# A change to a kernel

A Trainium2 kernel in raw Bass. Each change is traced through the code before it is run; then its result is given, and at the end why.

## The inputs

The reference program's inputs, by name, type and shape:

~~~text
L0_attn_x: float32 [16, 1024, 256]
L0_attn_W_qkv: float32 [256, 768]
L0_attn_b_qkv: float32 [768]
L0_attn_W_proj: float32 [256, 256]
L0_attn_b_proj: float32 [256]
L0_ffn_W_r: float32 [256, 256]
L0_ffn_W_k: float32 [256, 256]
L0_ffn_W_v: float32 [256, 256]
L0_ffn_mu_r: float32 [256]
L0_ffn_mu_k: float32 [256]
~~~

## The kernel

This version passes the check below.

~~~python
from contextlib import ExitStack
import numpy as np
import concourse.bass as bass
import concourse.mybir as mybir
F32 = mybir.dt.float32
BF16 = mybir.dt.bfloat16
ALU = mybir.AluOpType
ACT = mybir.ActivationFunctionType
P = 128
B, T, C = 16, 1024, 256
H, HS = 16, 16
EPS = 1e-5
CC = C // P
TT = T // P
CH = 256
CT = CH // P
NCH = T // CH
G = 4
NG = H // G
QC = 512
NQC = T // QC
KQ = QC // P
TERMS_Q = (0, 0, 0, 1, 1, 2)
TERMS_K = (0, 1, 2, 0, 1, 0)
NT = len(TERMS_Q)
KR = NT * HS
NP = 3
VW = HS + 1
VPAD = 32 - VW
NEG = -1e30
SCALE = HS ** -0.5
class Event:
    def __init__(self, sem, value, time=0.0):
        self.sem, self.value, self.time = sem, value, time
class Counter:
    def __init__(self, sem):
        self.sem, self.value, self.time = sem, 0, 0.0
    def bump(self, by, time):
        self.value += by
        self.time = time
        return Event(self, self.value, time)
    def now(self):
        return Event(self, self.value, self.time)
class Queue:
    def __init__(self, fixed, per, hop):
        self.ops, self.reached = [], {}
        self.fixed, self.per, self.hop, self.time = fixed, per, hop, 0.0
    def wait(self, *events):
        for e in events:
            if e is not None:
                self.time = max(self.time, e.time)
                if self.reached.get(e.sem, 0) < e.value:
                    self.reached[e.sem] = e.value
                    self.ops.append(lambda eng, s=e.sem.sem, v=e.value: eng.wait_ge(s, v))
    def do(self, make, after=(), sig=None, by=1, size=512):
        self.wait(*after)
        self.time += self.fixed + self.per * size
        if sig is None:
            self.ops.append(make)
            return None
        self.ops.append(lambda eng, s=sig.sem: make(eng).then_inc(s, by))
        return sig.bump(by, self.time + self.hop)
    def play(self, eng):
        for op in self.ops:
            op(eng)
class Chunk:
    running = None
    def __init__(self, steps):
        self.steps, self.need, self.count, self.over = steps, 0.0, 0, False
    def advance(self):
        outer, Chunk.running = Chunk.running, self
        try:
            event = next(self.steps)
            self.need = event.time if event is not None else 0.0
            self.count += 1
        except StopIteration:
            self.over = True
        Chunk.running = outer
class Work:
    def __init__(self, chunks, lag, start=0, stop=0, steps=0):
        self.chunks, self.lag, self.open = [Chunk(c) for c in chunks], lag, len(chunks)
        self.start, self.stop, self.steps = start, stop, steps
    @property
    def done(self):
        return sum(c.count for c in self.chunks)
    def candidates(self):
        ahead = None
        for c in self.chunks[:self.open]:
            if ahead is not None and not ahead.over and ahead.count - c.count < self.lag:
                return
            if not c.over:
                yield c
            ahead = c
    def step(self, now=None):
        while True:
            c = min(self.candidates(), key=lambda c: c.need, default=None)
            if c is None or now is not None and c.need > now:
                return False
            c.advance()
            if not c.over:
                return True
    def need(self):
        return min([c.need for c in self.candidates()], default=0.0)
    def finish(self):
        while self.step():
            pass
    def due(self, at):
        return max(0, min(self.steps, -(-self.steps * (at + 1 - self.start) // (self.stop - self.start))))
def macaron(nc, x, w_r, w_k, w_v, mu_r, mu_k, w_qk, b_qk, w_vv, b_v, w_p, b_p, rope_c, rope_s, out, nb=B):
    ctx = ExitStack()
    with ctx:
        def sb(name, shape, dt=F32):
            return ctx.enter_context(nc.sbuf_tensor(name, shape, dt))
        def counter(name):
            return Counter(ctx.enter_context(nc.semaphore(name)))
        NS, NM, ND = 2, 3, 2
        XR = 3
        RS = 3
        x_sb = sb("x_sb", [P, XR, TT, C])
        xt_sb = sb("xt_sb", [P, 2, CT, C])
        xn_sb = sb("xn_sb", [P, 2, CC, CH + 1])
        dif_sb = sb("dif_sb", [P, 2, CC, CH])
        carry_sb = sb("carry_sb", [P, 2, CC, 1])
        ka_sb = sb("ka_sb", [P, 2, CC, CH])
        st_sb = sb("st_sb", [P, 2, CT, 6])
        mv_sb = sb("mv_sb", [P, 2, CT, 2])
        rs_sb = sb("rs_sb", [P, 2, CT])
        mhalf_sb = sb("mhalf_sb", [P, CT])
        qb_sb = sb("qb_sb", [P, 2, 2, CH])
        sw_sb = sb("sw_sb", [P, 2, 2, CH])
        part_sb = sb("part_sb", [P, NP, 4, T], BF16)
        v_sb = sb("v_sb", [P, 2, TT, H * VW + VPAD])
        qr_sb = sb("qr_sb", [P, RS, G, T], BF16)
        kr_sb = sb("kr_sb", [P, RS, G, T], BF16)
        pt_sb = sb("pt_sb", [P, 2, G, QC])
        yt_sb = sb("yt_sb", [P, 2, QC])
        den_sb = sb("den_sb", [P, 2, G * QC // P])
        rden_sb = sb("rden_sb", [P, QC])
        yn_sb = sb("yn_sb", [P, NG, T])
        mx_sb = sb("mx_sb", [P, 2, 2, G * TT])
        mres_sb = sb("mres_sb", [P, 2, G * TT])
        mp_sb = sb("mp_sb", [P, 2, NP, G * TT], BF16)
        mt_sb = sb("mt_sb", [P, 2, P], BF16)
        wr_sb = sb("wr_sb", [P, CC, C])
        wk_sb = sb("wk_sb", [P, CC, C])
        wv_sb = sb("wv_sb", [P, CC, C])
        wqk_sb = sb("wqk_sb", [P, CC, 2 * C])
        wvv_sb = sb("wvv_sb", [P, CC, C])
        wp_sb = sb("wp_sb", [P, NG, C])
        mur_sb = sb("mur_sb", [P, CC])
        muk_sb = sb("muk_sb", [P, CC])
        bqk_sb = sb("bqk_sb", [P, 4])
        bv_sb = sb("bv_sb", [P, C])
        cos_sb = sb("cos_sb", [P, T])
        sin_sb = sb("sin_sb", [P, T])
        mask_sb = sb("mask_sb", [P, 2, QC], BF16)
        id_sb = sb("id_sb", [P, P])
        idb_sb = sb("idb_sb", [P, P], BF16)
        ps_s = ctx.enter_context(nc.psum_tensor("ps_s", [P, NS, QC], F32))
        ps_m = ctx.enter_context(nc.psum_tensor("ps_m", [P, NM, QC], F32))
        ps_y = ctx.enter_context(nc.psum_tensor("ps_y", [P, QC], F32))
        ps_d = ctx.enter_context(nc.psum_tensor("ps_d", [P, ND, QC], F32))
        consts_ffn = counter("consts_ffn")
        consts = counter("consts")
        x_in = [[counter(f"x_in{r}_{c}") for c in range(NCH)] for r in range(XR)]
        x_out = [[counter(f"x_out{r}_{c}") for c in range(NCH)] for r in range(XR)]
        swapped = [counter("swapped_q"), counter("swapped_k")]
        rows_in = [counter(f"rows_in{r}") for r in range(RS)]
        mrows_in = [counter(f"mrows_in{r}") for r in range(RS)]
        den_out = [counter("den_out0"), counter("den_out1")]
        den_in = [counter("den_in0"), counter("den_in1")]
        pe_score = counter("pe_score")
        pe_maxs = counter("pe_maxs")
        pe_pv = counter("pe_pv")
        pe_dense = counter("pe_dense")
        act_exp = counter("act_exp")
        act_dense = counter("act_dense")
        dve_max = counter("dve_max")
        dve_dense = counter("dve_dense")
        pool_mask = counter("pool_mask")
        pool_dense = counter("pool_dense")
        setup = counter("setup")
        setup_dve = counter("setup_dve")
        pe, act, dve, pool = Queue(0.0, 1 / 2400, 0.2), Queue(0.05, 1 / 1200, 0.1), Queue(0.06, 1 / 960, 0.1), Queue(0.15, 1 / 480, 0.1)
        sp = Queue(0.65, 0.0, 1.6)
        def chunked(w):
            return w.rearrange("(c p) n -> p c n", p=P)
        ev_zero = pool.do(lambda e: e.memset(wp_sb[:, :, :], 0.0), sig=setup)
        ffn_loads = [
            (wr_sb[:, :, :], chunked(w_r)), (wk_sb[:, :, :], chunked(w_k)), (wv_sb[:, :, :], chunked(w_v)),
            (mur_sb[:, :], mu_r), (muk_sb[:, :], mu_k),
        ]
        const_loads = [
            (wqk_sb[:, :, :], chunked(w_qk)), (wvv_sb[:, :, :], chunked(w_vv)),
            (bqk_sb[:, :], b_qk),
            (bv_sb[:, :], b_v.broadcast_to([P, C])), (cos_sb[:, :], rope_c), (sin_sb[:, :], rope_s),
        ]
        def load_x(b, c):
            r = b % XR
            src = x[b].rearrange("(t p) c -> p t c", p=P)[:, c * CT:(c + 1) * CT, :]
            return sp.do(lambda e: e.dma_start(x_sb[:, r, c * CT:(c + 1) * CT, :], src),
                         after=[x_out[r][c].now()], sig=x_in[r][c], by=16)
        x_ready = {}
        for c in range(NCH):
            x_ready[0, c] = load_x(0, c)
            if c == 0:
                for dst, src in ffn_loads:
                    sp.do(lambda e, d=dst, s=src: e.dma_start(d, s), sig=consts_ffn, by=16)
        ev_ffn = consts_ffn.now()
        for dst, src in const_loads:
            sp.do(lambda e, d=dst, s=src: e.dma_start(d, s), sig=consts, by=16)
        sp.wait(ev_zero)
        for g in range(NG):
            for j in range(G):
                h = G * g + j
                sp.do(lambda e, g=g, j=j, h=h: e.dma_start(wp_sb[32 * j:32 * j + HS, g, :], w_p[h * HS:(h + 1) * HS, :]),
                      sig=consts, by=16)
        sp.do(lambda e: e.dma_start(wp_sb[HS:HS + 1, 0, :], b_p), sig=consts, by=16)
        ev_const = consts.now()
        for b in range(1, min(nb, XR)):
            for c in range(NCH):
                x_ready[b, c] = load_x(b, c)
        pool.do(lambda e: e.memset(id_sb[:, :], 0.0), sig=setup)
        pool.do(lambda e: e.memset(idb_sb[:, :], 0.0), sig=setup)
        ev_mz = pool.do(lambda e: e.memset(mask_sb[:, :, :], 0.0), sig=setup)
        pool.wait(ev_mz)
        for t in (id_sb, idb_sb):
            pool.do(lambda e, t=t: e.affine_select(out=t[:, :], in_=t[:, :], compare_op=ALU.not_equal, fill=1.0,
                                                   base=0, pattern=[[-1, P]], channel_multiplier=1), sig=setup)
        pool.do(lambda e: e.affine_select(out=mask_sb[:, 1, QC - P:QC], in_=mask_sb[:, 1, QC - P:QC], compare_op=ALU.is_ge,
                                          fill=NEG, base=0, pattern=[[-1, P]], channel_multiplier=1), sig=setup)
        dve.do(lambda e: e.memset(rden_sb[:, :], 1.0), sig=setup_dve)
        pool.do(lambda e: e.memset(mhalf_sb[:, :], -0.5), sig=setup)
        heads = v_sb[:, :, :, 0:H * VW].rearrange("p b t (h w) -> p (b t) h w", w=VW)
        pool.do(lambda e: e.memset(heads[:, :, :, HS:VW], 1.0), sig=setup)
        ev_setup = pool.do(lambda e: e.memset(v_sb[:, :, :, H * VW:], 1.0), sig=setup)
        ev_wv = dve.do(lambda e: e.tensor_scalar(wv_sb[:, :, :], wv_sb[:, :, :], 0.25, None, ALU.mult),
                       after=[ev_ffn], sig=setup_dve)
        for q in (pe, act, dve, pool):
            q.wait(ev_ffn, ev_setup)
        pe.wait(ev_wv)
        count = {"score": 0, "maxs": 0, "tick": 0, "y": 0, "dense": 0}
        done = {}
        def last(*step):
            return done.get(step)
        def layernorm(b, c, s):
            r = b % XR
            for t in range(CT):
                ev = dve.do(lambda e, t=t: e.bn_stats(st_sb[:, s, t, :], x_sb[:, r, c * CT + t, :]),
                            after=[x_ready[b, c]], sig=dve_dense, size=256)
            for t in range(CT):
                ev_mv = dve.do(lambda e, t=t: e.bn_aggr(mv_sb[:, s, t, :], st_sb[:, s, t, :]),
                               after=[ev, last("rstd", s)], sig=dve_dense, size=16)
            yield ev_mv
            ev = pool.do(lambda e: e.tensor_scalar(rs_sb[:, s, :], mv_sb[:, s, :, 1], EPS, None, ALU.add),
                         after=[ev_mv, last("normed", s)], sig=pool_dense, size=16)
            done["rstd", s] = ev
            ev = pool.do(lambda e: e.tensor_tensor(rs_sb[:, s, :], rs_sb[:, s, :], mhalf_sb[:, :], ALU.pow),
                         after=[ev], sig=pool_dense, size=240)
            yield ev
            for t in range(CT):
                ev_xt = dve.do(lambda e, t=t: e.tensor_scalar(
                    xt_sb[:, s, t, :], x_sb[:, r, c * CT + t, :], mv_sb[:, s, t, 0:1], rs_sb[:, s, t:t + 1],
                    ALU.subtract, ALU.mult), after=[ev, last("transposed", s), last("x_added", s)], sig=dve_dense, size=256)
            done["normed", s] = ev_xt
            yield ev_xt
            return ev_xt
        READ_SLACK = 0.25
        held = {}
        def next_bank():
            count["dense"] += 1
            if count["dense"] % ND in held and len(held) < ND:
                count["dense"] += 1
            d = count["dense"] % ND
            if d in held:
                held[d].advance()
                assert d not in held
            return d
        def hold(d, ev):
            held[d] = Chunk.running
            return ev
        def read_ready():
            for chunk in list(held.values()):
                if chunk.need <= pe.time + READ_SLACK:
                    chunk.advance()
        def read(d, ev):
            done["dense_out", d] = ev
            held.pop(d, None)
        def transposed(s, ev_xt, ev_carry=None):
            d = next_bank()
            pe.wait(ev_xt, last("dense_out", d))
            for cc in range(CC):
                for t in range(CT):
                    final = (cc, t) == (CC - 1, CT - 1)
                    ev = pe.do(lambda e, d=d, cc=cc, t=t: e.transpose(
                        ps_d[:, d, cc * CH + t * P:cc * CH + (t + 1) * P], xt_sb[:, s, t, cc * P:(cc + 1) * P],
                        id_sb[:, :]), sig=pe_dense if final else None, size=P)
            done["transposed", s] = ev
            yield hold(d, ev)
            e2 = act.do(lambda e, d=d: e.activation(xn_sb[:, s, :, 1:CH + 1],
                                               by_half(ps_d[:, d, :]), ACT.Copy),
                        after=[ev, ev_carry, last("mixed", s), last("v_made", s)],
                        sig=act_dense)
            read(d, e2)
            return e2
        def product(parts, after):
            d = next_bank()
            pe.wait(*after, last("dense_out", d))
            for n, (cols, pairs) in enumerate(parts):
                for k, (l, r) in enumerate(pairs):
                    final = n == len(parts) - 1 and k == len(pairs) - 1
                    ev = pe.do(lambda e, d=d, cols=cols, l=l, r=r, k=k, m=len(pairs): e.matmul(
                        ps_d[:, d, cols], l, r, start=(k == 0), stop=(k == m - 1)), sig=pe_dense if final else None, size=4 * CH)
            return ev, d
        def halves(n):
            return slice(n * CH, (n + 1) * CH)
        def by_half(ap):
            return ap.rearrange("p (t n) -> p t n", t=CT)
        v_ready, parts_ready, y_ready, projected = {}, {}, {}, {}
        def ffn_chunk(b, c, s, finish=None):
            r = b % XR
            ev_xt = yield from layernorm(b, c, s)
            first = slice(0, 1)
            k = 0 if finish is None else 1
            if c == 0:
                ev_carry = pool.do(lambda e: e.memset(xn_sb[:, s, :, first], 0.0), after=[last("mixed", s)], sig=pool_dense)
            else:
                ev_carry = pool.do(lambda e: e.tensor_copy(xn_sb[:, s, :, first], carry_sb[:, k, :, :]),
                                   after=[last("carry_saved", k), last("mixed", s)], sig=pool_dense)
            ev_xn = yield from transposed(s, ev_xt, ev_carry)
            yield ev_xn
            done["carry_saved", k] = ev_saved = pool.do(
                lambda e: e.tensor_copy(carry_sb[:, k, :, :], xn_sb[:, s, :, CH:CH + 1]),
                after=[ev_xn, ev_carry], sig=pool_dense)
            cur, prev = xn_sb[:, s, :, 1:CH + 1], xn_sb[:, s, :, 0:CH]
            ev_d = pool.do(lambda e: e.tensor_tensor(dif_sb[:, s, :, :], cur, prev, ALU.subtract),
                           after=[ev_xn, ev_saved, last("r_made", s)], sig=pool_dense)
            yield ev_d
            for cc in range(CC):
                ev_xk = dve.do(lambda e, cc=cc: e.scalar_tensor_tensor(
                    out=ka_sb[:, s, cc, :], in0=dif_sb[:, s, cc, :], scalar=muk_sb[:, cc:cc + 1],
                    in1=xn_sb[:, s, cc, 0:CH], op0=ALU.mult, op1=ALU.add), after=[ev_d, last("kv_made", s)], sig=dve_dense, size=320)
            for cc in range(CC):
                ev_xr = dve.do(lambda e, cc=cc: e.scalar_tensor_tensor(
                    out=dif_sb[:, s, cc, :], in0=dif_sb[:, s, cc, :], scalar=mur_sb[:, cc:cc + 1],
                    in1=xn_sb[:, s, cc, 0:CH], op0=ALU.mult, op1=ALU.add), after=[ev_xk], sig=dve_dense, size=320)
            done["mixed", s] = ev_xr
            yield ev_xk
            ev, d = product([(halves(m), [(wk_sb[:, cc, m * P:(m + 1) * P], ka_sb[:, s, cc, :]) for cc in range(CC)])
                          for m in range(CC)], [ev_xk])
            yield hold(d, ev)
            ev_relu = act.do(lambda e, d=d: e.activation(ka_sb[:, s, :, :], by_half(ps_d[:, d, :]), ACT.Relu),
                             after=[ev, last("kv_made", s)], sig=act_dense)
            read(d, ev_relu)
            yield ev_relu
            ev_ka = act.do(lambda e: e.activation(ka_sb[:, s, :, :], ka_sb[:, s, :, :], ACT.Square),
                           after=[ev_relu], sig=act_dense)
            ev, d = product([(halves(t), [(dif_sb[:, s, cc, t * P:(t + 1) * P], wr_sb[:, cc, :]) for cc in range(CC)])
                          for t in range(CT)], [ev_xr])
            done["r_made", s] = ev
            yield hold(d, ev)
            ev_th = act.do(lambda e, d=d: e.activation(xt_sb[:, s, :, :], by_half(ps_d[:, d, :]), ACT.Tanh, scale=0.5),
                           after=[ev, last("transposed", s)], sig=act_dense)
            read(d, ev_th)
            yield ev_ka
            ev, d = product([(halves(t), [(ka_sb[:, s, cc, t * P:(t + 1) * P], wv_sb[:, cc, :]) for cc in range(CC)])
                          for t in range(CT)], [ev_ka])
            done["kv_made", s] = ev
            yield hold(d, ev)
            ev_u = dve.do(lambda e, d=d: e.scalar_tensor_tensor(
                out=xt_sb[:, s, :, :], in0=xt_sb[:, s, :, :], scalar=1.0, in1=by_half(ps_d[:, d, :]),
                op0=ALU.add, op1=ALU.mult), after=[ev, ev_th], sig=dve_dense)
            read(d, ev_u)
            yield ev_u
            xc = x_sb[:, r, c * CT:(c + 1) * CT, :]
            x_ready[b, c] = pool.do(lambda e: e.tensor_tensor(xc, xc, xt_sb[:, s, :, :], ALU.add),
                                    after=[ev_u, x_ready[b, c]], sig=pool_dense)
            done["x_added", s] = x_ready[b, c]
            if finish is not None:
                finish(b, c)
            yield
        FFN_STEPS = 14
        def qkv_chunk(b, c, s):
            ev_xt = yield from layernorm(b, c, s)
            ev_xn = yield from transposed(s, ev_xt)
            yield ev_xn
            biased, turned = [], []
            for n in range(2):
                ev, d = product([(halves(m), [(wqk_sb[:, cc, (2 * n + m) * P:(2 * n + m + 1) * P],
                                            xn_sb[:, s, cc, 1:CH + 1]) for cc in range(CC)]) for m in range(2)], [ev_xn])
                yield hold(d, ev)
                for m in range(2):
                    eb = act.do(lambda e, d=d, m=m, n=n: e.activation(
                        qb_sb[:, n, m, :], ps_d[:, d, halves(m)], ACT.Identity, bias=bqk_sb[:, 2 * n + m:2 * n + m + 1]),
                        after=[ev, last("low_made", n)], sig=act_dense, size=256)
                read(d, eb)
                sp.wait(eb, last("turned", n))
                for q in range(4):
                    es = sp.do(lambda e, n=n, q=q: e.dma_start(
                        sw_sb[32 * q:32 * q + 32, n, :, :], qb_sb[32 * (q ^ 1):32 * (q ^ 1) + 32, n, :, :]),
                        sig=swapped[n], by=16)
                biased.append(eb)
                turned.append(es)
                yield
            ev, d = product([(halves(t), [(xn_sb[:, s, cc, 1 + t * P:1 + (t + 1) * P], wvv_sb[:, cc, :])
                                       for cc in range(CC)]) for t in range(CT)], [ev_xn])
            done["v_made", s] = ev
            yield hold(d, ev)
            for t in range(CT):
                dst = v_sb[:, b % 2, c * CT + t, 0:H * VW].rearrange("p (h w) -> p h w", w=VW)[:, :, 0:HS]
                v_ready[b] = dve.do(lambda e, d=d, t=t, dst=dst: e.tensor_tensor(
                    dst, ps_d[:, d, halves(t)].rearrange("p (h d) -> p h d", d=HS),
                    bv_sb[:, :].rearrange("p (h d) -> p h d", d=HS), ALU.add),
                    after=[ev, last("pv", b % 2)], sig=dve_dense, size=256)
            read(d, v_ready[b])
            yield turned[0]
            cols = slice(c * CH, (c + 1) * CH)
            cos = cos_sb[:, cols].rearrange("p (o n) -> p o n", o=1).broadcast_to([P, 2, CH])
            sin = sin_sb[:, cols].rearrange("p (o n) -> p o n", o=1).broadcast_to([P, 2, CH])
            q = [qb_sb[:, n, :, :] for n in range(2)]
            w = [sw_sb[:, n, :, :] for n in range(2)]
            part = [[part_sb[:, i, 2 * n:2 * n + 2, cols] for i in range(NP)] for n in range(2)]
            ev1, ev2, ev3, ev4, ev5, ev6 = [{} for _ in range(6)]
            newest = [None]
            def turn(n):
                ev1[n] = pool.do(lambda e: e.tensor_tensor(q[n], q[n], cos, ALU.mult), after=[biased[n], turned[n]],
                                 sig=pool_dense)
                ev2[n] = dve.do(lambda e: e.tensor_tensor(w[n], w[n], sin, ALU.mult), after=[turned[n]], sig=dve_dense)
                newest[0] = ev1[n]
            def add(n):
                ev3[n] = dve.do(lambda e: e.tensor_tensor(q[n], q[n], w[n], ALU.add), after=[ev1[n], ev2[n]],
                                sig=dve_dense)
                done["turned", n] = newest[0] = ev3[n]
            def high(n):
                ev4[n] = act.do(lambda e: e.activation(part[n][0], q[n], ACT.Copy),
                                after=[ev3[n], last("all_gathered")], sig=act_dense)
                newest[0] = ev4[n]
            def rest(n):
                ev5[n] = pool.do(lambda e: e.tensor_tensor(q[n], q[n], part[n][0], ALU.subtract), after=[ev4[n]],
                                 sig=pool_dense)
                newest[0] = ev5[n]
            def middle(n):
                ev6[n] = act.do(lambda e: e.activation(part[n][1], q[n], ACT.Copy), after=[ev5[n]], sig=act_dense)
                newest[0] = ev6[n]
            def low(n):
                ev = pool.do(lambda e: e.tensor_tensor(part[n][2], q[n], part[n][1], ALU.subtract),
                             after=[ev6[n], last("all_gathered")], sig=pool_dense)
                done["low_made", n] = ev
                parts_ready[b] = parts_ready.get(b, []) + [ev4[n], ev6[n], ev]
            todo = [turn, add, high, rest, middle, low]
            for step in range(len(todo) + 1):
                if step < len(todo):
                    todo[step](0)
                if step > 0:
                    todo[step - 1](1)
                yield newest[0]
        QKV_STEPS = 18
        def proj_chunk(b, c):
            r = b % XR
            ev, d = product([(halves(t), [(yn_sb[:, g, (c * CT + t) * P:(c * CT + t + 1) * P], wp_sb[:, g, :])
                                       for g in range(NG)]) for t in range(CT)], y_ready[b])
            done["projected",] = ev
            projected[b] = projected.get(b, 0) + 1
            yield hold(d, ev)
            xc = x_sb[:, r, c * CT:(c + 1) * CT, :]
            x_ready[b, c] = dve.do(lambda e, d=d: e.tensor_tensor(xc, xc, by_half(ps_d[:, d, :]), ALU.add),
                                   after=[ev, x_ready[b, c]], sig=dve_dense)
            read(d, x_ready[b, c])
            yield
        def store(b, c):
            r = b % XR
            dst = out[b].rearrange("(t p) c -> p t c", p=P)[:, c * CT:(c + 1) * CT, :]
            sp.do(lambda e: e.dma_start(dst, x_sb[:, r, c * CT:(c + 1) * CT, :]), after=[x_ready[b, c]],
                  sig=x_out[r][c], by=16)
            if b + XR < nb:
                x_ready[b + XR, c] = load_x(b + XR, c)
        def first_ffn(b, **when):
            return Work([ffn_chunk(b, c, 0) for c in range(NCH)], FFN_STEPS, steps=NCH * FFN_STEPS, **when)
        def qkv(b, **when):
            return Work([qkv_chunk(b, c, 0) for c in range(NCH)], QKV_STEPS, steps=NCH * QKV_STEPS, **when)
        def first_chunks(b):
            def both(c):
                yield from ffn_chunk(b, c, c % 2)
                if c == 0:
                    for q in (pe, act, dve, pool):
                        q.wait(ev_const)
                yield from qkv_chunk(b, c, c % 2)
            return Work([both(c) for c in range(NCH)], (FFN_STEPS + QKV_STEPS) // 2)
        def second_ffn(b, **when):
            return Work([ffn_chunk(b, c, 1, store) for c in range(NCH)], FFN_STEPS, steps=NCH * FFN_STEPS, **when)
        def last_chunks(b, **when):
            def both(c):
                yield from proj_chunk(b, c)
                yield from ffn_chunk(b, c, c % 2, store)
            steps = PROJ_STEPS + FFN_STEPS
            return Work([both(c) for c in range(NCH)], steps // 2, steps=NCH // 2 * steps, **when)
        PROJ_STEPS = 2
        def projection(b, **when):
            return Work([proj_chunk(b, c) for c in range(NCH)], 1, steps=PROJ_STEPS * NCH, **when)
        rows_ready, mrows_ready, ev_ones = {}, {}, {}
        def gather_rows(n):
            b, g = divmod(n, NG)
            slot, m, base = n % RS, g // 2, 64 * (g % 2)
            assert len(parts_ready[b]) == 6 * NCH
            sp.wait(*parts_ready[b], last("scores", slot))
            for dst, tile, terms in ((kr_sb, 2 + m, TERMS_K), (qr_sb, m, TERMS_Q)):
                for t, part in enumerate(terms):
                    ev = sp.do(lambda e, dst=dst, tile=tile, t=t, part=part: e.dma_start(
                        dst[t * HS:(t + 1) * HS, slot, :, :], part_sb[base:base + 64, part, tile, :]),
                        sig=rows_in[slot], by=16)
                    if t % 2:
                        yield
            rows_ready[n] = ev
            if g == NG - 1:
                done["all_gathered",] = ev
        MAX_ORDER = [i for k in range(TT // 2) for i in (TT - 1 - k, k)]
        def max_units(n):
            slot, two = n % RS, n % 2
            for i in MAX_ORDER:
                for j in range(G):
                    for piece in range(i // KQ + 1):
                        u = count["maxs"] % NM
                        count["maxs"] += 1
                        k0 = piece * QC
                        width = min(QC, (i + 1) * P - k0)
                        pe.wait(rows_ready[n], last("max_taken", u))
                        ev = pe.do(lambda e, u=u, i=i, j=j, k0=k0, width=width: e.matmul(
                            ps_m[:, u, 0:width], qr_sb[0:KR, slot, j, i * P:(i + 1) * P],
                            kr_sb[0:KR, slot, j, k0:k0 + width], start=True, stop=True), sig=pe_maxs, size=width)
                        m0 = QC - width if k0 + width == (i + 1) * P else 0
                        done["max_taken", u] = dve.do(lambda e, u=u, i=i, j=j, piece=piece, width=width, m0=m0, diag=(k0 + width == (i + 1) * P): e.tensor_tensor_reduce(
                            ps_m[:, u, 0:width], ps_m[:, u, 0:width],
                            mask_sb[:, 1, m0:QC] if diag else mask_sb[:, 0, 0:width], 1.0, -3e38,
                            ALU.add, ALU.max, mx_sb[:, two, piece, j * TT + i:j * TT + i + 1]),
                            after=[ev, last("max_parts", two)], sig=dve_max, size=width)
                        yield last("max_taken", count["maxs"] % NM)
            late = [mx_sb[:, two, piece, :].rearrange("p (j i) -> p j i", i=TT)[:, :, KQ:TT] for piece in range(2)]
            e1 = dve.do(lambda e: e.tensor_tensor(late[0], late[0], late[1], ALU.max), after=[dve_max.now()], sig=dve_max)
            hi, mid, lo = (mp_sb[:, two, i, :] for i in range(NP))
            e1 = dve.do(lambda e: e.tensor_scalar(hi, mx_sb[:, two, 0, :], -1.0, None, ALU.mult),
                        after=[e1, last("max_transposed", two)], sig=dve_max)
            e1 = dve.do(lambda e: e.scalar_tensor_tensor(out=mres_sb[:, two, :], in0=mx_sb[:, two, 0, :], scalar=-1.0,
                                                         in1=hi, op0=ALU.mult, op1=ALU.subtract), after=[e1], sig=dve_max)
            done["max_parts", two] = e1
            e1 = dve.do(lambda e: e.tensor_copy(mid, mres_sb[:, two, :]), after=[e1], sig=dve_max)
            ev_mp = dve.do(lambda e: e.tensor_tensor(lo, mres_sb[:, two, :], mid, ALU.subtract), after=[e1], sig=dve_max,
                           size=320)
            yield ev_mp
            nrow = NP * G * TT
            d = next_bank()
            mt_ps = ps_d[:, d, 0:P // 2].bitcast(BF16)
            ev = pe.do(lambda e: e.transpose(mt_ps[0:nrow, :], mp_sb[:, two, :, :].rearrange("p i n -> p (i n)"),
                                             idb_sb[:, :]), after=[ev_mp, last("dense_out", d)], sig=pe_dense)
            done["max_transposed", two] = ev
            e2 = act.do(lambda e: e.activation(mt_sb[0:nrow, two, :], mt_ps[0:nrow, :], ACT.Copy),
                        after=[ev, last("max_rows", two)], sig=act_dense)
            done["dense_out", d] = e2
            mrows_ready[n] = sp.do(lambda e: e.dma_start(
                qr_sb[KR:KR + NP, slot, :, :].rearrange("o j (i q) -> o (j i) q", q=P), mt_sb[0:nrow, two, :]),
                after=[e2], sig=mrows_in[slot], by=16)
            done["max_rows", two] = mrows_ready[n]
            yield
        MAX_STEPS = G * sum(i // KQ + 1 for i in range(TT)) + 2
        def normalise(b, g, qc, ev_pv):
            k = count["y"] % 2
            count["y"] += 1
            e1 = act.do(lambda e: e.activation(yt_sb[:, k, :], ps_y[:, :], ACT.Copy),
                        after=[ev_pv, last("normalised", k)], sig=act_dense)
            done["y_out",] = e1
            spread = sp.do(lambda e: e.dma_start(den_sb[:, k, :], yt_sb[HS:HS + 32 * (G - 1) + 1:32, k, :]),
                           after=[e1, last("gathered_back", k)], sig=den_out[k], by=16)
            def later():
                yield spread
                e2 = dve.do(lambda e: e.reciprocal(den_sb[:, k, :], den_sb[:, k, :]), after=[spread], sig=dve_dense, size=100)
                back = sp.do(lambda e: e.dma_start(rden_sb[0:32 * (G - 1) + 1:32, :], den_sb[:, k, :]),
                             after=[e2, last("normalised_any")], sig=den_in[k], by=16)
                done["gathered_back", k] = back
                yield back
                e3 = dve.do(lambda e: e.stream_shuffle(rden_sb[:, :], rden_sb[:, :], [0] * 32), after=[back],
                            sig=dve_dense)
                yield e3
                assert g or qc or not b or projected[b - 1] == NCH
                e4 = pool.do(lambda e: e.tensor_tensor(yn_sb[:, g, qc * QC:(qc + 1) * QC], yt_sb[:, k, :],
                                                       rden_sb[:, :], ALU.mult), after=[e3, last("projected")],
                             sig=pool_dense)
                done["normalised", k] = done["normalised_any",] = e4
                y_ready[b] = [e4]
            return Work([later()], 1)
        def pv(tick):
            b, g, qc, kb, width, buf, ready = tick
            last_kb = KQ * (qc + 1) - 1
            pe.wait(ready, v_ready[b])
            if kb == 0:
                pe.wait(last("y_out"))
            for j in range(G):
                col = (G * g + j) * VW
                ev = pe.do(lambda e, j=j, col=col: e.matmul(
                    ps_y[32 * j:32 * j + 32, QC - width:QC], v_sb[:, b % 2, kb, col:col + 32],
                    pt_sb[:, buf, j, 0:width], start=(kb == 0), stop=(kb == last_kb)),
                    sig=pe_pv if j == G - 1 else None, size=width)
            done["pt_read", buf] = done["pv", b % 2] = ev
            if kb == last_kb:
                return normalise(b, g, qc, ev)
            return None
        def attention_tick(n, qc, kb, before, fill):
            b, g = divmod(n, NG)
            slot = n % RS
            buf = count["tick"] % 2
            count["tick"] += 1
            skip = max(0, kb - KQ * qc) * P
            width = QC - skip
            q0 = qc * QC + skip
            later = None
            for j in range(G):
                u = count["score"] % NS
                count["score"] += 1
                ev = pe.do(lambda e, j=j, u=u: e.matmul(
                    ps_s[:, u, 0:width], kr_sb[0:KR + NP, slot, j, kb * P:(kb + 1) * P],
                    qr_sb[0:KR + NP, slot, j, q0:q0 + width], start=True, stop=True),
                    after=[rows_ready[n], mrows_ready[n], ev_ones[slot], last("exp", u)], sig=pe_score, size=width)
                e2 = act.do(lambda e, j=j, u=u: e.activation(pt_sb[:, buf, j, 0:width], ps_s[:, u, 0:width],
                                                             ACT.Exp, scale=SCALE),
                            after=[ev, last("pt_read", buf)], sig=act_exp, size=width)
                done["exp", u] = e2
                fill(j, last("exp", (u + 1) % NS))
                if before is not None and (j == PV_LAST or j >= PV_AT and before[-1].time <= pe.time + PV_SLACK):
                    if j == PV_LAST:
                        fill(j, before[-1])
                    later = pv(before)
                    before = None
            done["scores", slot] = ev
            ready = e2
            if kb >= KQ * qc:
                diag = pt_sb[:, buf, :, 0:P]
                ready = pool.do(lambda e: e.affine_select(out=diag, in_=diag, compare_op=ALU.is_ge, fill=0.0, base=0,
                                                          pattern=[[0, G], [1, P]], channel_multiplier=-1),
                                after=[e2], sig=pool_mask)
            return (b, g, qc, kb, width, buf, ready), later
        first_chunks(0).finish()
        pool.wait(pool_dense.now())
        for slot in range(RS):
            ev_ones[slot] = pool.do(lambda e, slot=slot: e.memset(kr_sb[KR:KR + NP, slot, :, :], 1.0), sig=setup)
            pool.wait(ev_ones[slot])
        for n in range(2):
            Work([gather_rows(n)], 1).finish()
        Work([max_units(0)], 1).finish()
        n_groups = nb * NG
        ticks = [(qc, kb) for qc in range(NQC) for kb in range(KQ * (qc + 1))]
        NTK = len(ticks)
        PV_AT, PV_LAST = 2, 3
        PV_SLACK = 0.0
        GATHER_AT = [6, 1, 9, 6]
        PROJ_START, PROJ_STOP = 4, KQ + 1
        QKV_START, QKV_STOP = 14, 33
        assert NTK + GATHER_AT[1] < QKV_START and QKV_STOP <= 2 * NTK + GATHER_AT[2]
        SLACK, EARLY = 0.0, 16
        LATE_MAX, LATE = 10, 10
        END_START = KQ + 3
        ending_start = ((NG - 1) * NTK + END_START) * G
        before, later, gather = None, None, None
        for b in range(nb):
            streams = []
            if b > 0:
                streams.append(projection(b - 1, start=PROJ_START * G, stop=PROJ_STOP * G))
                streams.append(second_ffn(b - 1, start=7 * G,
                                          stop=(NG * NTK - 2 if b + 1 < nb else (NG - 1) * NTK) * G))
            if b + 1 == nb:
                ending = last_chunks(b, start=ending_start, stop=NG * NTK * G)
                ending.open = NCH // 2
                streams.append(ending)
            if b + 1 < nb:
                streams.append(first_ffn(b + 1, start=0, stop=(QKV_START - 1) * G))
                streams.append(qkv(b + 1, start=QKV_START * G, stop=QKV_STOP * G))
            for g in range(NG):
                n = b * NG + g
                maxima = Work([max_units(n + 1)], 1, 0, (NTK - 2) * G, MAX_STEPS) if n + 1 < n_groups else None
                for k, (qc, kb) in enumerate(ticks):
                    at = (g * NTK + k) * G
                    if at == PROJ_STOP * G and b > 0:
                        if later is not None:
                            later.finish()
                        streams[0].finish()
                    if at == QKV_START * G and b + 1 < nb:
                        gather.finish()
                        streams[-2].finish()
                    if at == QKV_STOP * G and b + 1 < nb:
                        streams[-1].finish()
                    if at == ending_start and b + 1 == nb:
                        later.finish()
                        for st in streams[:-1]:
                            st.finish()
                    if k == GATHER_AT[g] and n + 2 < n_groups:
                        gather = Work([gather_rows(n + 2)], 1)
                    def fill(p, bank, at=at, k=k):
                        if later is not None:
                            later.step(pe.time)
                        if gather is not None:
                            gather.step()
                        now = [(maxima, k * G + p)] if maxima is not None else []
                        now += [(st, at + p) for st in streams if st.start <= at + p]
                        read_ready()
                        for st, x in now:
                            while st.done < st.due(x):
                                late = LATE_MAX if st is maxima else LATE
                                if not st.step(pe.time) and not (st.due(x) - st.done > late and st.step()):
                                    break
                                read_ready()
                        while bank is not None and pe.time < bank.time:
                            ahead = [(st.need(), i, st) for i, (st, x) in enumerate(now) if st.done < st.due(x + EARLY)]
                            if not ahead or min(ahead)[0] > bank.time - SLACK or not min(ahead)[2].step():
                                break
                            read_ready()
                    if at == PROJ_START * G and b > 0 and later is not None:
                        later.finish()
                    before, nl = attention_tick(n, qc, kb, before, fill)
                    if nl is not None:
                        if later is not None:
                            later.finish()
                        later = nl
                if maxima is not None:
                    maxima.finish()
            for st in streams:
                if b + 1 < nb:
                    st.finish()
        if later is not None:
            later.finish()
        pv(before).finish()
        ending.open = NCH
        ending.finish()
        for r in range(XR):
            for c in range(NCH):
                sp.wait(x_out[r][c].now())
        block = ctx.enter_context(nc.Block())
        @block.tensor
        def _(eng):
            pe.play(eng)
        @block.scalar
        def _(eng):
            act.play(eng)
        @block.vector
        def _(eng):
            dve.play(eng)
        @block.gpsimd
        def _(eng):
            pool.play(eng)
        @block.sync
        def _(eng):
            sp.play(eng)
def rope_tables():
    pos = np.arange(T, dtype=np.float32)[:, None]
    i = np.arange(1, HS // 2 + 1, dtype=np.float32)[None]
    theta = (np.float32(1.0) / np.float32(10000.0) ** (np.float32(2.0) * (i - np.float32(1.0)) / np.float32(HS))).astype(np.float32)
    ang = (pos * theta).astype(np.float32)
    cos, sin = np.cos(ang).T, np.sin(ang).T
    signed = np.stack([-sin, sin])
    cos = np.broadcast_to(cos[None, None, :, None, :], (2, 2, HS // 2, G, T))
    signed = np.broadcast_to(signed[None, :, :, None, :], (2, 2, HS // 2, G, T))
    return (np.ascontiguousarray(cos.reshape(P, T), dtype=np.float32),
            np.ascontiguousarray(signed.reshape(P, T), dtype=np.float32))
def kernel(L0_attn_x, L0_attn_W_qkv, L0_attn_b_qkv, L0_attn_W_proj, L0_attn_b_proj, L0_ffn_W_r, L0_ffn_W_k,
           L0_ffn_W_v, L0_ffn_mu_r, L0_ffn_mu_k):
    import concourse.bacc as bacc
    from concourse.bass_utils import run_bass_kernel_spmd
    x = np.ascontiguousarray(L0_attn_x)
    w = np.asarray(L0_attn_W_qkv).reshape(C, 2, 2, G, 3, HS // 2, 2)
    bq = np.asarray(L0_attn_b_qkv).reshape(2, 2, G, 3, HS // 2, 2)
    w_qk = w[:, :, :, :, 0:2].transpose(0, 4, 1, 2, 6, 5, 3).reshape(C, 2 * C)
    b_qk = bq[:, :, :, 0:2].transpose(3, 0, 1, 5, 4, 2).reshape(4, P).T
    w_v = np.asarray(L0_attn_W_qkv).reshape(C, H, 3, HS)[:, :, 2].reshape(C, C)
    b_v = np.asarray(L0_attn_b_qkv).reshape(H, 3, HS)[:, 2].reshape(1, C)
    rope_c, rope_s = rope_tables()
    arrays = {
        "x": x,
        "w_r": np.asarray(L0_ffn_W_r).T, "w_k": np.asarray(L0_ffn_W_k).T, "w_v": np.asarray(L0_ffn_W_v).T,
        "mu_r": np.asarray(L0_ffn_mu_r).reshape(CC, P).T, "mu_k": np.asarray(L0_ffn_mu_k).reshape(CC, P).T,
        "w_qk": w_qk, "b_qk": b_qk, "w_vv": w_v, "b_v": b_v,
        "w_p": np.asarray(L0_attn_W_proj), "b_p": np.asarray(L0_attn_b_proj).reshape(1, C),
        "rope_c": rope_c, "rope_s": rope_s,
    }
    arrays = {n: np.ascontiguousarray(a) for n, a in arrays.items()}
    nc = bacc.Bacc("TRN2", target_bir_lowering=False, num_devices=1)
    aps = {n: nc.dram_tensor(n, a.shape, mybir.dt.from_np(a.dtype), kind="ExternalInput").ap() for n, a in arrays.items()}
    out = nc.dram_tensor("out", x.shape, mybir.dt.from_np(x.dtype), kind="ExternalOutput").ap()
    macaron(nc, out=out, nb=x.shape[0], **aps)
    r = run_bass_kernel_spmd(nc, [arrays], core_ids=[0])
    return r.results[0]["out"]
~~~

## The check

Each version is built for the chip and then run in the instruction-level simulator with its race detector on. The run must end, and the outputs must be finite and agree with the reference within bounds. A version can fail by a data race, a semaphore race, a deadlock, NaN or inf, wrong values, a read of memory that it has not written, or a refusal by the build. The simulator fills memory that was never written with NaN and refuses most reads of bytes that still belong to an earlier tile.

## Change 1, to the kernel above

~~~diff
--- before.py
+++ after.py
@@ -65,8 +65,8 @@
             op(eng)
 class Chunk:
     running = None
-    def __init__(self, steps):
-        self.steps, self.need, self.count, self.over = steps, 0.0, 0, False
+    def __init__(self, steps, lag=0):
+        self.steps, self.lag, self.need, self.count, self.over = steps, lag, 0.0, 0, False
     def advance(self):
         outer, Chunk.running = Chunk.running, self
         try:
@@ -77,8 +77,9 @@
             self.over = True
         Chunk.running = outer
 class Work:
-    def __init__(self, chunks, lag, start=0, stop=0, steps=0):
-        self.chunks, self.lag, self.open = [Chunk(c) for c in chunks], lag, len(chunks)
+    def __init__(self, chunks, lag=0, start=0, stop=0, steps=0):
+        self.chunks = [c if isinstance(c, Chunk) else Chunk(c, lag) for c in chunks]
+        self.open = len(chunks)
         self.start, self.stop, self.steps = start, stop, steps
     @property
     def done(self):
@@ -86,7 +87,7 @@
     def candidates(self):
         ahead = None
         for c in self.chunks[:self.open]:
-            if ahead is not None and not ahead.over and ahead.count - c.count < self.lag:
+            if ahead is not None and not ahead.over and ahead.count - c.count < c.lag:
                 return
             if not c.over:
                 yield c
@@ -474,10 +475,10 @@
                   sig=x_out[r][c], by=16)
             if b + XR < nb:
                 x_ready[b + XR, c] = load_x(b + XR, c)
-        def first_ffn(b, **when):
-            return Work([ffn_chunk(b, c, 0) for c in range(NCH)], FFN_STEPS, steps=NCH * FFN_STEPS, **when)
-        def qkv(b, **when):
-            return Work([qkv_chunk(b, c, 0) for c in range(NCH)], QKV_STEPS, steps=NCH * QKV_STEPS, **when)
+        def incoming(b, **when):
+            return Work([Chunk(ffn_chunk(b, c, c % 2), FFN_STEPS // 2) for c in range(NCH)] +
+                        [Chunk(qkv_chunk(b, c, c % 2), QKV_LAG if c else FFN_STEPS // 2) for c in range(NCH)],
+                        steps=NCH * (FFN_STEPS + QKV_STEPS), **when)
         def first_chunks(b):
             def both(c):
                 yield from ffn_chunk(b, c, c % 2)
@@ -487,7 +488,7 @@
                 yield from qkv_chunk(b, c, c % 2)
             return Work([both(c) for c in range(NCH)], (FFN_STEPS + QKV_STEPS) // 2)
         def second_ffn(b, **when):
-            return Work([ffn_chunk(b, c, 1, store) for c in range(NCH)], FFN_STEPS, steps=NCH * FFN_STEPS, **when)
+            return Work([ffn_chunk(b, c, c % 2, store) for c in range(NCH)], FFN_STEPS // 2, steps=NCH * FFN_STEPS, **when)
         def last_chunks(b, **when):
             def both(c):
                 yield from proj_chunk(b, c)
@@ -495,6 +496,7 @@
             steps = PROJ_STEPS + FFN_STEPS
             return Work([both(c) for c in range(NCH)], steps // 2, steps=NCH // 2 * steps, **when)
         PROJ_STEPS = 2
+        QKV_LAG = 11
         def projection(b, **when):
             return Work([proj_chunk(b, c) for c in range(NCH)], 1, steps=PROJ_STEPS * NCH, **when)
         rows_ready, mrows_ready, ev_ones = {}, {}, {}
@@ -516,6 +518,7 @@
         MAX_ORDER = [i for k in range(TT // 2) for i in (TT - 1 - k, k)]
         def max_units(n):
             slot, two = n % RS, n % 2
+            yield rows_ready[n]
             for i in MAX_ORDER:
                 for j in range(G):
                     for piece in range(i // KQ + 1):
@@ -560,7 +563,7 @@
                 after=[e2], sig=mrows_in[slot], by=16)
             done["max_rows", two] = mrows_ready[n]
             yield
-        MAX_STEPS = G * sum(i // KQ + 1 for i in range(TT)) + 2
+        MAX_STEPS = G * sum(i // KQ + 1 for i in range(TT)) + 3
         def normalise(b, g, qc, ev_pv):
             k = count["y"] % 2
             count["y"] += 1
@@ -649,41 +652,47 @@
         NTK = len(ticks)
         PV_AT, PV_LAST = 2, 3
         PV_SLACK = 0.0
-        GATHER_AT = [6, 1, 9, 6]
+        GATHER_AT = [4, 1, 7, 4]
         PROJ_START, PROJ_STOP = 4, KQ + 1
-        QKV_START, QKV_STOP = 14, 33
-        assert NTK + GATHER_AT[1] < QKV_START and QKV_STOP <= 2 * NTK + GATHER_AT[2]
+        QKV_START, IN_STOP = 14, 31
+        assert NTK + GATHER_AT[1] < QKV_START and IN_STOP <= 2 * NTK + GATHER_AT[2]
         SLACK, EARLY = 0.0, 16
         LATE_MAX, LATE = 10, 10
         END_START = KQ + 3
         ending_start = ((NG - 1) * NTK + END_START) * G
+        def maxima_of(m):
+            return Work([max_units(m)], 1, ((m - 1) * NTK - MAX_AHEAD) * G, (m * NTK - MAX_MARGIN) * G, MAX_STEPS)
+        MAX_AHEAD, MAX_MARGIN = 2, 2
+        maxima = {1: maxima_of(1)}
         before, later, gather = None, None, None
         for b in range(nb):
             streams = []
             if b > 0:
                 streams.append(projection(b - 1, start=PROJ_START * G, stop=PROJ_STOP * G))
-                streams.append(second_ffn(b - 1, start=7 * G,
-                                          stop=(NG * NTK - 2 if b + 1 < nb else (NG - 1) * NTK) * G))
+                between = (IN_STOP, NG * NTK - 1) if b + 1 < nb else (PROJ_STOP + 1, (NG - 1) * NTK)
+                streams.append(second_ffn(b - 1, start=between[0] * G, stop=between[1] * G))
             if b + 1 == nb:
                 ending = last_chunks(b, start=ending_start, stop=NG * NTK * G)
                 ending.open = NCH // 2
                 streams.append(ending)
             if b + 1 < nb:
-                streams.append(first_ffn(b + 1, start=0, stop=(QKV_START - 1) * G))
-                streams.append(qkv(b + 1, start=QKV_START * G, stop=QKV_STOP * G))
+                streams.append(incoming(b + 1, start=0, stop=(IN_STOP - 1) * G))
+                streams[-1].open = NCH
             for g in range(NG):
                 n = b * NG + g
-                maxima = Work([max_units(n + 1)], 1, 0, (NTK - 2) * G, MAX_STEPS) if n + 1 < n_groups else None
                 for k, (qc, kb) in enumerate(ticks):
                     at = (g * NTK + k) * G
+                    if k == NTK - MAX_AHEAD and n + 2 < n_groups:
+                        gather.finish()
+                        maxima[n + 2] = maxima_of(n + 2)
                     if at == PROJ_STOP * G and b > 0:
                         if later is not None:
                             later.finish()
                         streams[0].finish()
                     if at == QKV_START * G and b + 1 < nb:
                         gather.finish()
-                        streams[-2].finish()
-                    if at == QKV_STOP * G and b + 1 < nb:
+                        streams[-1].open = 2 * NCH
+                    if at == IN_STOP * G and b + 1 < nb:
                         streams[-1].finish()
                     if at == ending_start and b + 1 == nb:
                         later.finish()
@@ -691,17 +700,17 @@
                             st.finish()
                     if k == GATHER_AT[g] and n + 2 < n_groups:
                         gather = Work([gather_rows(n + 2)], 1)
-                    def fill(p, bank, at=at, k=k):
+                    def fill(p, bank, at=at, n=n, k=k):
                         if later is not None:
                             later.step(pe.time)
                         if gather is not None:
                             gather.step()
-                        now = [(maxima, k * G + p)] if maxima is not None else []
+                        now = [(m, (n * NTK + k) * G + p) for m in maxima.values()]
                         now += [(st, at + p) for st in streams if st.start <= at + p]
                         read_ready()
                         for st, x in now:
                             while st.done < st.due(x):
-                                late = LATE_MAX if st is maxima else LATE
+                                late = LATE if st in streams else LATE_MAX
                                 if not st.step(pe.time) and not (st.due(x) - st.done > late and st.step()):
                                     break
                                 read_ready()
@@ -717,8 +726,8 @@
                         if later is not None:
                             later.finish()
                         later = nl
-                if maxima is not None:
-                    maxima.finish()
+                if n + 1 in maxima:
+                    maxima.pop(n + 1).finish()
             for st in streams:
                 if b + 1 < nb:
                     st.finish()
~~~

### Trace

1. The diff in order.
 - `Chunk`, `Work`: the lag moves from the Work to each Chunk.
 - `incoming` replaces `first_ffn` and `qkv`: four ffn chunks (lag 7, slot `c % 2`), then qkv chunks (lag 7 for the first, `QKV_LAG` = 11 for the others). It touches st, mv, rs, xt, xn, dif, ka, and the unslotted `qb_sb`, `sw_sb`.
 - `second_ffn`: slot `c % 2`, lag 7.
 - `max_units`: one leading yield; MAX_STEPS +3.
 - Tick constants: GATHER_AT, IN_STOP = 31, second_ffn window.
 - `maxima` becomes a dictionary; one Work may start two ticks early.
 - `fill` iterates over it and binds `n`.

2. Can incoming and second_ffn use a slot together? In a middle batch second_ffn opens at tick 31, and `streams[-1].finish()` runs at `IN_STOP * G` before that tick's fill. It ends in the batch-end finish. In the last batch there is no incoming, and at `ending_start` the earlier streams are finished. Closed. The assertions read 12+1 < 14 and 31 <= 24+7; both hold.

3. Do ffn chunks c and c+2 collide in one slot? The yields number 14: layernorm 3, transpose hold 4, xn 5, dif 6, xk 7, hold 8, relu 9, hold 10, ka 11, hold 12, u 13, end 14. Chunk c+1 moves 6→7 with c >= 13, so c+2 first runs with c >= 13. Advance 1 writes only st and mv. Their readers are, for st, the DVE `bn_aggr`, and for mv, the rstd Pool op, which is waited on, and the DVE normalise emitted long before with `normed` recorded. Advance 2 of c+2 needs c+1 at 8, hence c at 14, so `x_added` is recorded before xt is rewritten at advance 3. The carry is saved at c's advance 6, and c+1 reads it at its advance 4 with c >= 10. Closed.

4. Does qkv0 start too soon? It waits for ffn3 >= 7, hence ffn2 >= 13. Its advance 3 needs ffn3 at 9 and so ffn2 over. qkv1 on slot 1 needs qkv0 >= 11, when ffn3 is over. `x_ready` is set for both. Closed.

5. qkv chunks also share `qb_sb[:, n]`. The advances number: layernorm 1-3, transpose hold 4, xn 5, product n=0 hold 6, bias n=0 and swap DMAs 7, product n=1 hold 8, bias n=1 9, v hold 10, v add 11. Then 12 turn(0); 13 add(0), turn(1); 14 high(0), add(1); 15 rest(0), high(1); 16 middle(0), rest(1); 17 low(0), middle(1); 18 low(1). The total of 18 agrees with QKV_STEPS.

6. Question: when c+1 writes qb n=0 at advance 7, is c's `low_made` for n=0 recorded? It is recorded at c's advance 17. By candidates, the move 6→7 needs c.count - 6 >= 11, that is c >= 17, which would be exact. The move 5→6 needs only c >= 16.

7. However, a held chunk is also advanced outside candidates: `read_ready` does `if chunk.need <= pe.time + READ_SLACK: chunk.advance()`. After advance 6 the need is the product's event, `pe.time + hop` = pe.time + 0.2. READ_SLACK is 0.25. So the `read_ready()` that follows every successful `st.step(...)` in `fill` advances it at once, with no lag test. The move 6→7 then happens with c still at 16.

8. Is 5→6 really taken at c = 16? At c = 13 the yielded need is turn(1)'s Pool event. c+1's pow event (advance 2) was put in Pool's queue before turn(1), so c+1 takes advance 3 first. At c = 14 the need is `ev3[1]`, behind c+1's `ev_xt` in DVE's queue. c+1 therefore takes 4, and read_ready makes it 5, with its need set to the transpose evacuation on ACT. c's advance 15 puts high(1) behind that on ACT. Advance 16 yields `ev5[1]`, Pool's rest(1), which waits for high(1) and is later still. `min(..., key=need)` now picks c+1. Advances 6 and 7 follow. This is the normal order for the pairs (0,1), (1,2), (2,3) of every incoming batch; it could only be missed if c+1 lagged behind or the work fell to `finish()`, which calls no read_ready.

9. The emitted instructions: ACT writes `qb_sb[:, 0, m, :]` with `after=[ev, last("low_made", n)]`, where low_made is still that of chunk c-1. Afterwards c's low(0) is emitted on Pool: `tensor_tensor(part[0][2], q[0], part[0][1], subtract)`, waiting on `ev6[0]` and all_gathered. `ev6[0]` is ACT's middle(0), ahead of the new bias write in ACT's queue, so it does not cover that write. The bias write waits on PE's product and never on low(0), so the read that should precede it is not ordered before it. The Trainium skill's architecture page says the engines run in parallel and synchronize only through semaphores, and that unsynchronized access to one memory is a hazard. Should Pool happen to have waited on a later ACT event (an exp for the mask), the read would be ordered but of the wrong chunk: wrong values instead.

10. Half n=1: advance 9 can be forced from hold 8, but 7→8 needs c >= 18, so low(1) is recorded. `sw_sb`: `turned` for n=0 is recorded at 13, before c+1's advance 7. Both close. In the passing code qkv lag 18 kept chunks apart, and first_chunks' lag of 16 puts c past its end when c+1 reaches its first qkv product.

11. xn between qkv chunks: slots alternate, and the write two chunks later waits on `v_made` and `mixed`. c+2 starts at c+1 >= 11, so c is over. Closed.

12. Maxima: groups n+1 and n+2 differ in parity for mx, mres, mp, mt. PSUM bank u is guarded by `max_taken` from a shared count. `gather.finish()` runs before `maxima_of(n + 2)`, so `rows_ready` exists at its first yield. Slot (n+2)%3 was last scored by group n-1, which gather waits for. Each Work is popped and finished before its group is scored. The step count grows by the one new yield. Closed.

13. Weighing: the single fault is the premature qb n=0 overwrite. It arises from 5→6 at lag 11 plus the untested forced advance, on nearly every overlapped qkv pair. The generated stream has ACT's bias write and Pool's low(0) read of the same SBUF bytes with no order between them. The race detector should report that before the values are compared; wrong values rank second.

Verdict before the run: it fails with a data race (chance of passing: 8 in 100).

### Result

The version failed with a data race.

~~~text
RaceCondition: Single-core race (core 0)
WRITE(qb_sb) without proper synchronization with prior op READ(qb_sb) which is Pool instruction #121, but this WRITE is only synchronized with Pool instructions through #119.
Prior Instruction I-41847 :  PL TensorTensor wait:S[rows_in0]>=384 out=[dt.bfloat16@part_sb_set+8192:[[12288, 128], [1024, 2], [1, 256]]] in=[dt.float32@qb_sb_set:[[1024, 128], [1, 512]], dt.bfloat16@part_sb_set+4096:[[12288, 128], [1024, 2], [1, 256]]] op=AluOpType.subtract  update:S[pool_dense]++1
Current Instruction I-21304 : ACT Activation wait:S[pe_dense]>=56 out=[dt.float32@qb_sb_set:[[1024, 128], [1, 256]]] in=[dt.float32@ps_d_set:[[1024, 128], [1, 256]], dt.float32@bqk_sb_set:[[4, 128], [1, 1]], 1, 0] func=ActivationFunctionType.Identity  update:S[act_dense]++1
Prior Instruction Traceback:
  File 
~~~

## Trying a fix

Steps 7 to 9 found it: ACT I-21304 is the next chunk's bias write of `qb_sb` half 0, and Pool I-41847, #121, is `low(0)`; the write is ordered only through #119. `QKV_LAG = 11` must cover the forced advance. The traceback is cut.

~~~diff
--- before.py
+++ after.py
@@ -497,5 +497,5 @@
             return Work([both(c) for c in range(NCH)], steps // 2, steps=NCH // 2 * steps, **when)
         PROJ_STEPS = 2
-        QKV_LAG = 11
+        QKV_LAG = 12
         def projection(b, **when):
             return Work([proj_chunk(b, c) for c in range(NCH)], 1, steps=PROJ_STEPS * NCH, **when)
~~~

With lag 12 the move 5→6 needs the chunk ahead at 17, where `low(0)` has recorded `low_made`, so even a forced 6→7 waits for it. The move 7→8 needs the chunk ahead over, which covers half 1 of `qb_sb` and of `sw_sb`; half 0 of `sw_sb` is covered by `turned`, recorded at 13. No memory or step count changes, and `IN_STOP` still ends the stream with `finish()`. The remaining risk is a fault elsewhere in the regrouped streams or early maxima, hidden by this one; the recount found none. Chance of passing: 87 in 100.

The patched version passed the check.

The pass confirms that one more step of lag closes the reported race and that the check finds no second fault in the regrouped streams; the patched version was not run on a chip. The patch cures the order and gives up one step of overlap between neighbouring qkv chunks; the first qkv chunk keeps its lag of 7 behind the last ffn chunk. `next_bank` can also force a held chunk's advance without a lag test, but only when both banks are held.

## Why change 1 failed

The deciding rule comes from the code: `last(...)` sees only events already recorded, so a wait taken from it orders a write only behind reads emitted earlier. The lag therefore has to hold from the step before the hold: 5 + 12 = 17, the step that records `low_made` for n=0. The old lag of 18 protected the same lines. The Trainium skill's architecture page says that engines run in parallel and synchronize only through semaphores, so a chip could subtract from overwritten data too (not run).

The trace in hindsight. Steps 6, 7 and 9 decided it and hold: the event recorded at advance 17, the product allowed at 16, and the forced advance past the lag test. The failing run settles that the early bias write does occur and that Pool's other waits did not order it by accident. Step 8's event-time ordering was reasoned rather than computed, and its claim for the three pairs of every batch is not run; the message names one pair. The patched version keeps the 2-tick early maxima, the shared slots and the carry, which agrees with steps 2 to 4, 11 and 12 for the simulator only.

To carry over. When chunks that share an unslotted buffer are overlapped by a step lag, count the step that records the reader's event against the writer's step, and count forced advances such as `read_ready`, which skip the lag test, from the step before the hold.
